# A change to a kernel

A Trainium2 kernel in raw Bass. Each change is traced through the code before it is run; then its result is given, and at the end why.

## The inputs

From the reference program:

~~~python
kernel_name = 'mk_conv_seq_d2_conv_nhwc256_r4_a34858'
~~~

The reference program's inputs, by name, type and shape:

~~~text
x: float32 [16, 16, 16, 64]
L0_conv_w_theta: float32 [64, 8]
L0_conv_w_phi: float32 [64, 8]
L0_conv_w_g: float32 [64, 32]
L0_conv_w_o: float32 [32, 64]
L0_conv_b_o: float32 [64]
L0_conv_sigma: float32 []
L1_conv_W_in: float32 [256, 64]
L1_conv_conv_w: float32 [128, 1, 4]
L1_conv_conv_b: float32 [128]
L1_conv_W_x: float32 [48, 128]
L1_conv_W_dt: float32 [128, 16]
L1_conv_b_dt: float32 [128]
L1_conv_A_log: float32 [128, 16]
L1_conv_Dp: float32 [128]
L1_conv_W_out: float32 [64, 128]
L1_conv_rms_w1: float32 [64]
L1_conv_rms_wf: float32 [64]
L1_conv_ln_w: float32 [64]
L1_conv_ln_b: float32 [64]
~~~

## The kernel

This version passes the check below. Parts that the changes do not touch are left out, as marked.

~~~python
import concourse.bass as bass
from concourse import mybir
from contextlib import ExitStack
F32 = mybir.dt.float32
BF16 = mybir.dt.bfloat16
ALU = mybir.AluOpType
ACT = mybir.ActivationFunctionType
AX = mybir.AxisListType
IMAGES, SIDE, C = 16, 16, 64
L = SIDE * SIDE
POOLED = L // 4
KEY, VAL = C // 8, C // 2
I = 2 * C
N = 16
R = 16
TAPS = 4
DIRS = 4
T = DIRS * L
HALF = T // 2
CHUNKS = L // 128
PADDED = L + 4
EPS = 1e-5
COPIES = 3
SPLIT_ROWS = 32 * COPIES
C_ROW = SPLIT_ROWS
A_RING, H_RING, C_RING = 4, 8, 4
LAG = 3
EXP_LN, SILU = "natural_log_exp_and_others", "silu_and_others"
THETA, PHI, G = 0, 32, 64
class Image:
    def __init__(self, pair, offset):
        self.pair, self.offset = pair, offset
        self.num = 2 * pair + offset
        self.buf = offset % 2
    def __add__(self, d):
        return Image(self.pair, self.offset + d)
def at_least(eng, sem, value):
    if not isinstance(value, int) or value > 0:
        eng.wait_ge(sem, value)
def all_at_least(eng, *waits):
    values = [v if isinstance(v, int) else eng.snap(eng.to_reg(v)) for _, v in waits]
    for (sem, _), value in zip(waits, values):
        at_least(eng, sem, value)
def build(nc, a, out):
    ctx = ExitStack()
    with ctx:
        def sb(name, shape, dt=F32):
            return ctx.enter_context(nc.sbuf_tensor(name, shape, dt))
        def ps(name, shape):
            return ctx.enter_context(nc.psum_tensor(name, shape, F32))
        def sem(name):
            return ctx.enter_context(nc.semaphore(name))
        ident = sb("ident", [128, 128])
# ... lines 54 to 61 left out
        w_conv = sb("w_conv", [128, 2, I])
# ... lines 63 to 66 left out
        diag_d = sb("diag_d", [I, I])
# ... lines 68 to 70 left out
        w_bc = sb("w_bc", [I, C_ROW + N])
# ... lines 72 to 97 left out
        x2 = [sb(f"x2_{q}", [128, L]) for q in range(2)]
# ... lines 99 to 102 left out
        xpad = sb("xpad", [128, DIRS, PADDED])
        u = [sb(f"u_{q}", [I, T]) for q in range(2)]
        gate = [sb(f"gate_{q}", [I, L]) for q in range(2)]
        x2l = [sb(f"x2l_{q}", [128, CHUNKS * C]) for q in range(2)]
# ... lines 107 to 139 left out
        ps_y = ps("ps_y", [128, T])
        ps_w = ps("ps_w", [128, T])
        w0, w1 = ps_w[:, 0:HALF], ps_w[:, HALF:T]
        c_dram = [nc.dram_tensor(f"c_dram_{q}", [N, T], F32, kind="Internal").ap() for q in range(2)]
# ... lines 144 to 151 left out
        qkv_done = sem("qkv_done")
# ... lines 153 to 168 left out
        padded = sem("padded")
        conv_done = sem("conv_done")
# ... lines 171 to 183 left out
        bc_mm = sem("bc_mm")
        hi_done = sem("hi_done")
        c_rows_done = sem("c_rows_done")
# ... lines 187 to 189 left out
        lo_done = sem("lo_done")
        c_stored = sem("c_stored")
        x2l_ps = sem("x2l_ps")
        x2l_done = sem("x2l_done")
# ... lines 194 to 202 left out
        hid_done = sem("hid_done")
# ... lines 204 to 226 left out
        def grid(view):
            return view.rearrange("p (h w) -> p h w", h=SIDE)
# ... lines 229 to 260 left out
        N_LOADS = len(loads) + len(gapped_loads)
        block = ctx.enter_context(nc.Block())
        def program(eng, setup, attend, project, steps, finish):
            setup()
            first = Image(0, 0)
            for part in attend(first):
                part()
            for part in project(first):
                part()
            for part in attend(first + 1):
                part()
            steps(first, None, first + 1, first + 2)
            steps(first + 1, first, first + 2, first + 3)
            with eng.Fori(0, (IMAGES - 4) // 2) as pair:
                for offset in (2, 3):
                    b = Image(pair, offset)
                    steps(b, b + -1, b + 1, b + 2)
            last = Image(0, IMAGES - 1)
            steps(last + -1, last + -2, last, None)
            steps(last, last + -1, None, None)
            for part in finish(last):
                part()
        @block.sync
        def _(sp):
            def setup():
                for dst, src in loads:
                    sp.dma_start(dst, src).then_inc(weights_in, 16)
                sp.wait_ge(gaps_zeroed, 2)
                for dst, src in gapped_loads:
                    sp.dma_start(dst, src).then_inc(weights_in, 16)
            def load_x(j):
                all_at_least(sp, (xb_done, j.num), (qkv_done, j.num))
                sp.wait_ge(weights_ready, 1)
                for half in range(2):
                    sp.dma_start(xt[C * half:C * half + C, :], a["x_t"][j.num, :, :]).then_inc(x_loaded, 16)
            def store_c(j):
                all_at_least(sp, (c_rows_done, j.num + 1), (products, N * (j.num - 1)))
                sp.dma_start(c_dram[j.buf], c_rows[C_ROW:C_ROW + N, :]).then_inc(c_stored, 16)
            def load_c(b, n):
                stored_c = [(c_stored, 16 * (b.num + 1))] if n == 0 else []
                all_at_least(sp, *stored_c, (products, N * b.num + n - C_RING + 1))
                sp.dma_start(c_all[n % C_RING][:, :], c_dram[b.buf][n, :].partition_broadcast(128)
                             ).then_inc(c_loaded[n % C_RING], 16)
            def store_out(j):
                sp.wait_ge(ofin_done, j.num + 1)
                sp.wait_ge(weights_ready, 1)
                sp.dma_start(out[j.num, :, :].rearrange("(k p) c -> p k c", p=128), ofin[:, :, :]
                             ).then_inc(stored, 16)
            def attend(j):
                return [lambda: load_x(j)]
            def project(j):
                return [lambda: store_c(j)]
            def finish(j):
                return [lambda: store_out(j)]
            def steps(b, done, coming, later):
                for n in range(N):
                    load_c(b, n)
                    if n == 8 and later:
                        load_x(later)
                    if n == 14 and coming:
                        store_c(coming)
                    if n == 15 and done:
                        store_out(done)
            program(sp, setup, attend, project, steps, finish)
            sp.wait_ge(stored, 16 * IMAGES)
        @block.tensor
        def _(pe):
            mm = nc.tensor.matmul
            def setup():
                pe.wait_ge(weights_in, 16 * N_LOADS)
                mm(w0[:, 0:I], w_x_dt[:, :], w_dt[:, :], start=True, stop=True).then_inc(step_w_done, 1)
                pe.wait_ge(weights_ready, 1)
            def qkv(j):
                pe.wait_ge(x_loaded, 32 * (j.num + 1))
                at_least(pe, lo_done, j.num)
                mm(w0[:, 0:L], w_qkv[:, :], xt[:, :], start=True, stop=True).then_inc(qkv_done, 1)
            def scores(j):
                pe.wait_ge(pooled_done, j.num + 1)
                for k in range(CHUNKS):
                    mm(w0[:, POOLED * k:POOLED * (k + 1)], theta[:, 128 * k:128 * (k + 1)], phi_p[:, :],
                       start=True, stop=True)
                mm(w0[0:POOLED, 2 * C:4 * C], g_p[:, :], w_o2[:, :], start=True, stop=True
                   ).then_inc(scores_done, 1)
            def attn_turn(j):
                pe.wait_ge(attn_done, j.num + 1)
                pe.wait_ge(gw_done, j.num + 1)
                for k in range(CHUNKS):
                    last = mm(w0[0:POOLED, 128 * k:128 * (k + 1)], attn[:, k, :], ident[:, :], start=True, stop=True)
                last.then_inc(attn_t_ps, 1)
            def attn_out(j):
                pe.wait_ge(attn_t_done, j.num + 1)
                pe.wait_ge(gw_done, j.num + 1)
                mm(w0[:, L:2 * L], gw[:, :], attn_t[:, :], start=True, stop=True).then_inc(o_done, 1)
            def x2_turn(j):
                pe.wait_ge(x2_done, j.num + 1)
                for k in range(CHUNKS):
                    last = mm(w0[:, L + C * k:L + C * (k + 1)], x2[j.buf][0:C, 128 * k:128 * (k + 1)], ident[0:C, 0:C],
                              start=True, stop=True)
                last.then_inc(x2l_ps, 1)
            def mean_square(j):
                pe.wait_ge(x2sq_done, j.num + 1)
                mm(w0[:, 0:L], mean_w[:, :], x2sq[:, :], start=True, stop=True).then_inc(ms_done, 1)
            def conv(j, half):
                pe.wait_ge(padded, 2 * DIRS * j.num + DIRS * (half + 1))
                if half == 0:
                    pe.wait_ge(x2l_done, j.num + 1)
                else:
                    at_least(pe, hid_done, j.num - 1)
                for tap2 in range(2):
                    mm(ps_w[:, HALF * half:HALF * (half + 1)], w_conv[:, tap2, :],
                       xpad[:, 2 * half:2 * half + 2, 2 * tap2:2 * tap2 + L],
                       start=(tap2 == 0), stop=(tap2 == 1)).then_inc(conv_done, 1)
            def gate_proj(j):
                pe.wait_ge(u_done, 2 * j.num + 1)
                mm(w0[:, 0:L], w_gate[:, :], xn[j.buf][:, :], start=True, stop=True).then_inc(gate_mm, 1)
            def step_proj(j):
                pe.wait_ge(gate_done, j.num + 1)
                pe.wait_ge(u_done, 2 * (j.num + 1))
                for half in range(2):
                    last = mm(ps_w[:, HALF * half:HALF * (half + 1)], w_step[:, :],
                              u[j.buf][:, HALF * half:HALF * (half + 1)], start=True, stop=True)
                last.then_inc(step_mm, 1)
            def bc_proj(j):
                pe.wait_ge(relx_done, j.num + 1)
                for half in range(2):
                    last = mm(ps_w[0:C_ROW + N, HALF * half:HALF * (half + 1)], w_bc[:, :],
                              u[j.buf][:, HALF * half:HALF * (half + 1)], start=True, stop=True)
                last.then_inc(bc_mm, 1)
            def b_rest(j, level):
                rows = 32 * (COPIES - level)
                pe.wait_ge(hi_done if level == 1 else mid_done, j.num + 1)
                for half in range(2):
                    last = mm(ps_w[0:rows, HALF * half:HALF * (half + 1)], neg_ident[0:SPLIT_ROWS, 0:rows],
                              b_parts[j.buf][:, HALF * half:HALF * (half + 1)], start=False, stop=True,
                              skip_group_check=True)
                last.then_inc(rest1_mm if level == 1 else rest2_mm, 1)
            def out_proj(j):
                pe.wait_ge(yg_done, DIRS * (j.num + 1))
                if j.offset < IMAGES - 1:
                    pe.wait_ge(lo_done, j.num + 2)
                at_least(pe, hid_done, j.num)
                for d in range(DIRS):
                    for k in range(CHUNKS):
                        m = CHUNKS * d + k
                        last = mm(w1[:, C * m:C * (m + 1)], yg[:, d, 128 * k:128 * (k + 1)], w_out[:, :],
                                  start=True, stop=True)
                last.then_inc(out_mm, 1)
            def spread_b(b, n):
                if n == 0:
                    pe.wait_ge(lo_done, b.num + 1)
                at_least(pe, scans, N * b.num + n - 1)
                for half in range(2):
                    last = mm(ps_b[n % 2][:, HALF * half:HALF * (half + 1)], pick_b[:, n, :],
                              b_parts[b.buf][:, HALF * half:HALF * (half + 1)], start=True, stop=True)
                last.then_inc(b_all_done, 1)
            def skip(b):
                for half in range(2):
                    mm(ps_y[:, HALF * half:HALF * (half + 1)], diag_d[:, :],
                       u[b.buf][:, HALF * half:HALF * (half + 1)], start=False, stop=False)
            def sum_state(b, n):
                pe.wait_ge(products, N * b.num + n + 1)
                if n == 0:
                    at_least(pe, yg_done, DIRS * b.num)
                for half in range(2):
                    last = mm(ps_y[:, HALF * half:HALF * (half + 1)], ident[:, :],
                              state[n % H_RING][:, HALF * half:HALF * (half + 1)],
                              start=(n == 0), stop=(n == N - 1))
                last.then_inc(sums, 1)
            def attend(j):
                return [lambda: qkv(j)]
            def project(j):
                return [lambda g=g: g(j) for g in (scores, attn_turn, attn_out, x2_turn, mean_square)] + [
                    lambda: conv(j, 0), lambda: conv(j, 1), lambda: gate_proj(j), lambda: step_proj(j),
                    lambda: bc_proj(j), lambda: b_rest(j, 1), lambda: b_rest(j, 2)]
            def finish(j):
                return [lambda n=n: sum_state(j, n) for n in range(N - LAG, N)] + [lambda: out_proj(j)]
            def steps(b, done, coming, later):
                spread_b(b, 0)
                for n in range(N):
                    if n < N - 1:
                        spread_b(b, n + 1)
                    if n > LAG:
                        sum_state(b, n - LAG)
                    elif n < LAG and done:
                        sum_state(done, N - LAG + n)
                    if n == 0 and coming:
                        scores(coming)
                    if n == 2 and coming:
                        attn_turn(coming)
                    if n == 3 and coming:
                        attn_out(coming)
                    if n == LAG:
                        sum_state(b, 0)
                    if n == 4 and done:
                        out_proj(done)
                    if n == 5 and coming:
                        x2_turn(coming)
                        mean_square(coming)
                    if n == 6:
                        skip(b)
                    if n in (7, 8) and coming:
                        conv(coming, n - 7)
                    if n == 9 and coming:
                        gate_proj(coming)
                    if n == 10 and coming:
                        step_proj(coming)
                    if n == 11 and coming:
                        bc_proj(coming)
                    if n == 13 and coming:
                        b_rest(coming, 1)
                    if n == 14 and coming:
                        b_rest(coming, 2)
                    if n == 15 and later:
                        qkv(later)
            program(pe, setup, attend, project, steps, finish)
        @block.scalar
        def _(act):
            f = nc.scalar.activation
            def setup():
                act.wait_ge(weights_in, 16 * N_LOADS)
# ... lines 481 to 483 left out
            def add_bias(j):
                act.wait_ge(x_loaded, 32 * (j.num + 1))
                at_least(act, x2_done, j.num)
                f(xb[:, :], xt[:, :], ACT.Identity, bias=sigma_b[:, :]).then_inc(xb_done, 1)
            def softmax_exp(j):
                act.wait_ge(nmax_done, j.num + 1)
                at_least(act, attn_done, j.num)
                for k in range(CHUNKS):
                    last = f(esc[:, k, :], w0[:, POOLED * k:POOLED * (k + 1)], ACT.Exp, bias=nmax[:, k:k + 1],
                             accum_out=esum[:, k:k + 1])
                last.then_inc(esc_done, 1)
            def attn_copy(j):
                act.wait_ge(attn_t_ps, j.num + 1)
                at_least(act, o_done, j.num)
                f(attn_t[:, :], w0[0:POOLED, 0:L], ACT.Copy).then_inc(attn_t_done, 1)
            def square(j):
                act.wait_ge(x2_done, j.num + 1)
                at_least(act, ms_done, j.num)
                f(x2sq[:, :], x2[j.buf][0:C, :], ACT.Square).then_inc(x2sq_done, 1)
            def rms_inverse(j):
                act.wait_ge(ms_done, j.num + 1)
                f(ln1[:, :], w0[:, 0:L], ACT.Ln, bias=eps[:, :]).then_inc(ln1_done, 1)
                at_least(act, xn_done, j.num)
                act.wait_ge(ln1_done, j.num + 1)
                f(rinv1[:, :], ln1[:, :], ACT.Exp, scale=-0.5).then_inc(rinv1_done, 1)
            def pad(j):
                act.wait_ge(xn_done, j.num + 1)
                at_least(act, conv_done, 4 * j.num)
                for d in range(DIRS):
                    f(grid(xpad[0:C, d, 3:3 + L]), ordered(xn[j.buf][0:C, :], d), ACT.Copy).then_inc(padded, 1)
                    f(grid(xpad[C:, d, 2:2 + L]), ordered(xn[j.buf][C:, :], d), ACT.Copy).then_inc(padded, 1)
            def conv_silu(j):
                act.preload_act_table_set(SILU)
                act.wait_ge(conv_done, 4 * j.num + 2)
                at_least(act, sums, N * (j.num - 1))
                at_least(act, du_done, j.num - 1)
                f(u[j.buf][:, 0:HALF], w0, ACT.Silu, bias=conv_b[:, :]).then_inc(u_done, 1)
                act.wait_ge(conv_done, 4 * (j.num + 1))
                f(u[j.buf][:, HALF:T], w1, ACT.Silu, bias=conv_b[:, :]).then_inc(u_done, 1)
            def gate_silu(j):
                act.wait_ge(gate_mm, j.num + 1)
                at_least(act, yg_done, DIRS * (j.num - 1))
                f(gate[j.buf][:, :], w0[:, 0:L], ACT.Silu).then_inc(gate_done, 1)
                act.preload_act_table_set(EXP_LN)
            def softplus_in(j):
                act.wait_ge(step_mm, j.num + 1)
                f(absx[:, :], ps_w[:, :], ACT.Abs, bias=b_dt[:, :]).then_inc(absx_done, 1)
                at_least(act, soft_done, j.num)
                f(relx[:, :], ps_w[:, :], ACT.Relu, bias=b_dt[:, :]).then_inc(relx_done, 1)
            def softplus_exp(j):
                act.wait_ge(absx_done, j.num + 1)
                at_least(act, rest_done, j.num)
                f(expx[:, :], absx[:, :], ACT.Exp, scale=-1.0).then_inc(expx_done, 1)
                act.wait_ge(expx_done, j.num + 1)
                f(onex[:, :], expx[:, :], ACT.Identity, bias=one[:, :]).then_inc(onex_done, 1)
            def softplus_ln(j):
                act.wait_ge(onex_done, j.num + 1)
                f(lnx[:, :], onex[:, :], ACT.Ln).then_inc(lnx_done, 1)
            def b_hi(j):
                act.wait_ge(bc_mm, j.num + 1)
                at_least(act, b_all_done, N * (j.num - 1))
                f(b_parts[j.buf][:, :], ps_w[0:SPLIT_ROWS, :], ACT.Copy).then_inc(hi_done, 1)
            def c_copy(j):
                act.wait_ge(bc_mm, j.num + 1)
                at_least(act, c_stored, 16 * j.num)
                f(c_rows[C_ROW:C_ROW + N, :], ps_w[C_ROW:C_ROW + N, :], ACT.Copy).then_inc(c_rows_done, 1)
            def b_mid(j):
                act.wait_ge(rest1_mm, j.num + 1)
                f(b_parts[j.buf][0:64, :], ps_w[0:64, :], ACT.Copy).then_inc(mid_done, 1)
            def b_lo(j):
                act.wait_ge(rest2_mm, j.num + 1)
                f(b_parts[j.buf][0:32, :], ps_w[0:32, :], ACT.Copy).then_inc(lo_done, 1)
            def decays(b, n):
                if n == 0:
                    act.wait_ge(step_done, b.num + 1)
                at_least(act, scans, N * b.num + n - A_RING + 1)
                f(decay[n % A_RING][:, :, 1:L], step[b.buf][:, :].rearrange("p (d t) -> p d t", d=DIRS)[:, :, 1:L],
                  ACT.Exp, scale=a_neg[:, n:n + 1]).then_inc(decay_done, 1)
            def hid_inverse(j):
                act.wait_ge(hid_done, j.num + 1)
                at_least(act, hln_done, j.num)
                for d in range(DIRS):
                    for k in range(CHUNKS):
                        m = CHUNKS * d + k
                        last = f(hidsq[:, m, :], hid[:, d, C * k:C * (k + 1)], ACT.Square, accum_out=hsum[:, m:m + 1])
                last.then_inc(hsum_done, 1)
                act.wait_ge(hsum_done, j.num + 1)
                f(hln[:, :], hsum[:, :], ACT.Ln, bias=eps[:, :], scale=1.0 / C).then_inc(hln_done, 1)
                act.wait_ge(hln_done, j.num + 1)
                at_least(act, hnorm_done, j.num)
                f(hinv[:, :], hln[:, :], ACT.Exp, scale=-0.5).then_inc(hinv_done, 1)
            def out_inverse(j):
                act.wait_ge(ovar_done, j.num + 1)
                f(oln[:, :], ovar[:, :], ACT.Ln, bias=eps[:, :], scale=1.0 / C).then_inc(oln_done, 1)
                act.wait_ge(oln_done, j.num + 1)
                at_least(act, onorm_done, j.num)
                f(oinv[:, :], oln[:, :], ACT.Exp, scale=-0.5).then_inc(oinv_done, 1)
            def attend(j):
                return []
            def project(j):
                return [lambda g=g: g(j) for g in (
                    add_bias, softmax_exp, attn_copy, square, rms_inverse, pad, conv_silu, gate_silu, softplus_in,
                    softplus_exp, b_hi, c_copy, softplus_ln, b_mid, b_lo)]
            def finish(j):
                return [lambda g=g: g(j) for g in (hid_inverse, out_inverse)]
            def steps(b, done, coming, later):
                for n in range(N):
                    decays(b, n)
                    if n == 3 and coming:
                        add_bias(coming)
                        softmax_exp(coming)
                    if n == 4 and coming:
                        attn_copy(coming)
                    if n == 6 and coming:
                        square(coming)
                    if n == 6 and done:
                        hid_inverse(done)
                    if n == 7 and coming:
                        rms_inverse(coming)
                    if n == 8 and coming:
                        pad(coming)
                    if n == 11 and coming:
                        conv_silu(coming)
                        gate_silu(coming)
                    if n == 12 and done:
                        out_inverse(done)
                    if n == 13 and coming:
                        softplus_in(coming)
                        softplus_exp(coming)
                        b_hi(coming)
                        softplus_ln(coming)
                    if n == 14 and coming:
                        c_copy(coming)
                        b_mid(coming)
                    if n == 15 and coming:
                        b_lo(coming)
            program(act, setup, attend, project, steps, finish)
        @block.gpsimd
        def _(pool):
            tt = nc.gpsimd.tensor_tensor
            def setup():
                nc.gpsimd.memset(w_bc[:, :], 0.0).then_inc(gaps_zeroed, 1)
                nc.gpsimd.memset(xpad[:, :, :], 0.0).then_inc(zeroed, 1)
                for r in range(A_RING):
                    nc.gpsimd.memset(decay[r][:, :, 0:1], 0.0).then_inc(zeroed, 1)
                pool.wait_ge(weights_ready, 1)
            def soft_sum(j):
                pool.wait_ge(lnx_done, j.num + 1)
                pool.wait_ge(relx_done, j.num + 1)
                at_least(pool, step_done, j.num)
                tt(soft[:, :], lnx[:, :], relx[:, :], ALU.add).then_inc(soft_done, 1)
            def soft_add(j):
                pool.wait_ge(soft_done, j.num + 1)
                pool.wait_ge(rest_done, j.num + 1)
                at_least(pool, decay_done, N * (j.num - 1))
                at_least(pool, du_done, j.num - 1)
                tt(step[j.buf][:, :], soft[:, :], lost[:, :], ALU.add).then_inc(step_done, 1)
            def product(b, n):
                pool.wait_ge(scans, N * b.num + n + 1)
                pool.wait_ge(c_loaded[n % C_RING], 16 * ((N // C_RING) * b.num + n // C_RING + 1))
                tt(state[n % H_RING][:, :], state[n % H_RING][:, :], c_all[n % C_RING][:, :], ALU.mult
                   ).then_inc(products, 1)
            def hid_norm(j):
                pool.wait_ge(hinv_done, j.num + 1)
                at_least(pool, osum_done, j.num)
                h8 = hid[:, :, :].rearrange("p d (k c) -> p (d k) c", c=C)
                tt(hnorm[:, :, :], h8, hinv[:, :].unsqueeze(2).broadcast_to([128, DIRS * CHUNKS, C]), ALU.mult
                   ).then_inc(hnorm_done, 1)
            def out_average(j):
                pool.wait_ge(osum_done, j.num + 1)
                at_least(pool, ocen_done, j.num)
                tt(oavg[:, :, :], osum[:, :, :], wf4_rows[:, :].unsqueeze(1).broadcast_to([128, CHUNKS, C]), ALU.mult
                   ).then_inc(oavg_done, 1)
            def out_square(j):
                pool.wait_ge(ocen_done, j.num + 1)
                at_least(pool, ovar_done, j.num)
                tt(osq[:, :, :], ocen[:, :, :], ocen[:, :, :], ALU.mult).then_inc(osq_done, 1)
# ... lines 661 to 671 left out
            def attend(j):
                return []
            def project(j):
                return [lambda g=g: g(j) for g in (soft_sum, soft_add)]
            def finish(j):
                return [lambda g=g: g(j) for g in (hid_norm, out_average, out_square, out_norm)]
            def steps(b, done, coming, later):
                for n in range(N):
                    product(b, n)
                    if n == 7 and done:
                        hid_norm(done)
                    if n == 8 and done:
                        out_average(done)
                    if n == 9 and done:
                        out_square(done)
                    if n == 11 and done:
                        out_norm(done)
                    if n == 12 and coming:
                        soft_sum(coming)
                    if n == 13 and coming:
                        soft_add(coming)
            program(pool, setup, attend, project, steps, finish)
        @block.vector
        def _(dve):
            v = nc.vector
            def setup():
                v.memset(mean_w[:, :], 1.0 / C).then_inc(zeroed, 1)
# ... lines 699 to 715 left out
                dve.wait_ge(zeroed, A_RING + 5)
                v.tensor_copy(w_step[:, :], w0[:, 0:I]).then_inc(weights_ready, 1)
                dve.wait_ge(weights_ready, 1)
            def pool2x2(dst, src):
# ... lines 720 to 722 left out
            def pooling(j):
                dve.wait_ge(qkv_done, j.num + 1)
                at_least(dve, scores_done, j.num)
                pool2x2(phi_p[:, :], w0[PHI:PHI + KEY, 0:L])
                pool2x2(g_p[:, :], w0[G:G + VAL, 0:L])
                v.tensor_copy(theta[:, :], w0[THETA:THETA + KEY, 0:L]).then_inc(pooled_done, 1)
            def row_max(j):
                dve.wait_ge(scores_done, j.num + 1)
                at_least(dve, o_done, j.num)
                v.tensor_copy(gw[:, :], w0[0:POOLED, 2 * C:4 * C]).then_inc(gw_done, 1)
                at_least(dve, esc_done, j.num)
                v.tensor_reduce(nmax[:, :], w0[:, 0:CHUNKS * POOLED].rearrange("p (k m) -> p k m", k=CHUNKS), AX.X,
                                ALU.max, negate=True).then_inc(nmax_done, 1)
            def attn_norm(j):
                dve.wait_ge(esc_done, j.num + 1)
                v.reciprocal(erec[:, :], esum[:, :]).then_inc(erec_done, 1)
                dve.wait_ge(erec_done, j.num + 1)
                at_least(dve, attn_t_ps, j.num)
                v.tensor_tensor(attn[:, :, :], esc[:, :, :], erec[:, :].unsqueeze(2).broadcast_to([128, CHUNKS, POOLED]),
                                ALU.mult).then_inc(attn_done, 1)
            def residual(j):
                dve.wait_ge(o_done, j.num + 1)
                dve.wait_ge(xb_done, j.num + 1)
                at_least(dve, x2l_ps, j.num - 1)
                v.scalar_tensor_tensor(x2[j.buf][:, :], w0[:, L:2 * L], sigma[:, :], xb[:, :], ALU.mult, ALU.add
                                       ).then_inc(x2_done, 1)
            def rms(j):
                dve.wait_ge(rinv1_done, j.num + 1)
                dve.wait_ge(x2_done, j.num + 1)
                at_least(dve, gate_mm, j.num - 1)
                at_least(dve, padded, 2 * DIRS * (j.num - 1))
                v.tensor_tensor(xn[j.buf][:, :], x2[j.buf][:, :], rinv1[:, :], ALU.mult).then_inc(xn_done, 1)
            def soft_rest(j):
                dve.wait_ge(onex_done, j.num + 1)
                at_least(dve, step_done, j.num)
                v.scalar_tensor_tensor(lost[:, :], onex[:, :], 1.0, expx[:, :], ALU.subtract, ALU.subtract, reverse1=True
                                       ).then_inc(rest_done, 1)
            def scan_weight(j):
                dve.wait_ge(step_done, j.num + 1)
                dve.wait_ge(u_done, 2 * (j.num + 1))
                at_least(dve, input_done, N * (j.num - 1))
                v.tensor_tensor(du[j.buf][:, :], step[j.buf][:, :], u[j.buf][:, :], ALU.mult).then_inc(du_done, 1)
            def x2_copy(j):
                dve.wait_ge(x2l_ps, j.num + 1)
                at_least(dve, hid_done, j.num - 1)
                v.tensor_copy(x2l[j.buf][:, :], w0[:, L:L + CHUNKS * C]).then_inc(x2l_done, 1)
            def scan(b, n):
                if n == 0:
                    dve.wait_ge(du_done, b.num + 1)
                dve.wait_ge(b_all_done, N * b.num + n + 1)
                v.tensor_tensor(ps_b[n % 2][:, :], du[b.buf][:, :], ps_b[n % 2][:, :], ALU.mult
                                ).then_inc(input_done, 1)
                dve.wait_ge(input_done, N * b.num + n + 1)
                dve.wait_ge(decay_done, N * b.num + n + 1)
                at_least(dve, sums, N * b.num + n - H_RING + 1)
                v.tensor_tensor_scan(state[n % H_RING][:, :], decay[n % A_RING][:, :, :].rearrange("p d t -> p (d t)"),
                                     ps_b[n % 2][:, :], 0.0, ALU.mult, ALU.add).then_inc(scans, 1)
            def gated(j):
                dve.wait_ge(sums, N * (j.num + 1))
                dve.wait_ge(gate_done, j.num + 1)
                at_least(dve, out_mm, j.num)
                for d in range(DIRS):
                    v.tensor_tensor(grid(yg[:, d, :]), ordered(ps_y[:, L * d:L * (d + 1)], d), grid(gate[j.buf][:, :]),
                                    ALU.mult).then_inc(yg_done, 1)
            def hidden(j):
                dve.wait_ge(out_mm, j.num + 1)
                dve.wait_ge(x2l_done, j.num + 1)
                at_least(dve, hnorm_done, j.num)
                v.tensor_tensor(hid[:, :, :], w1.rearrange("p (d x) -> p d x", d=DIRS),
                                x2l[j.buf][:, :].unsqueeze(1).broadcast_to([128, DIRS, CHUNKS * C]), ALU.add
                                ).then_inc(hid_done, 1)
            def dir_sum(j):
                dve.wait_ge(hnorm_done, j.num + 1)
                at_least(dve, oavg_done, j.num)
                v.tensor_reduce(osum[:, :, :].rearrange("p k c -> p (k c)"),
                                hnorm[:, :, :].rearrange("p (d k) c -> p (k c) d", d=DIRS), AX.X, ALU.add
                                ).then_inc(osum_done, 1)
            def centre(j):
                dve.wait_ge(oavg_done, j.num + 1)
                v.tensor_reduce(omean[:, :], oavg[:, :, :], AX.X, ALU.add).then_inc(omean_done, 1)
                dve.wait_ge(omean_done, j.num + 1)
                at_least(dve, onorm_done, j.num)
                v.scalar_tensor_tensor(ocen[:, :, :], omean[:, :].unsqueeze(2).broadcast_to([128, CHUNKS, C]), -1.0 / C,
                                       oavg[:, :, :], ALU.mult, ALU.add).then_inc(ocen_done, 1)
            def variance(j):
                dve.wait_ge(osq_done, j.num + 1)
                at_least(dve, oln_done, j.num)
                v.tensor_reduce(ovar[:, :], osq[:, :, :], AX.X, ALU.add).then_inc(ovar_done, 1)
            def attend(j):
                return []
            def project(j):
                return [lambda g=g: g(j) for g in (pooling, row_max, attn_norm, residual, rms, x2_copy, soft_rest,
                                                   scan_weight)]
            def finish(j):
                return [lambda g=g: g(j) for g in (gated, hidden, dir_sum, centre, variance)]
            def steps(b, done, coming, later):
                for n in range(N):
                    scan(b, n)
                    if n == 0 and coming:
                        pooling(coming)
                    if n == 1 and coming:
                        row_max(coming)
                    if n == 2 and coming:
                        attn_norm(coming)
                    if n == 3 and done:
                        gated(done)
                    if n == 4 and coming:
                        residual(coming)
                    if n == 5 and done:
                        hidden(done)
                    if n == 6 and coming:
                        rms(coming)
                        x2_copy(coming)
                    if n == 8 and done:
                        dir_sum(done)
                    if n == 9 and done:
                        centre(done)
                    if n == 10 and done:
                        variance(done)
                    if n == 13 and coming:
                        soft_rest(coming)
                    if n == 15 and coming:
                        scan_weight(coming)
            program(dve, setup, attend, project, steps, finish)
def kernel(x, L0_conv_w_theta, L0_conv_w_phi, L0_conv_w_g, L0_conv_w_o, L0_conv_b_o, L0_conv_sigma, L1_conv_W_in,
           L1_conv_conv_w, L1_conv_conv_b, L1_conv_W_x, L1_conv_W_dt, L1_conv_b_dt, L1_conv_A_log, L1_conv_Dp,
           L1_conv_W_out, L1_conv_rms_w1, L1_conv_rms_wf, L1_conv_ln_w, L1_conv_ln_b):
    import numpy as np
    import concourse.bacc as bacc
    from concourse.bass_utils import run_bass_kernel_spmd
    x = np.asarray(x)
    arrays = {
# ... lines 855 to 863 left out
        "onehot": np.tile(np.eye(32, N, dtype=np.float32), (COPIES, 1)),
# ... lines 865 to 867 left out
    aps = {name: nc.dram_tensor(f"in_{name}", v.shape, mybir.dt.from_np(v.dtype), kind="ExternalInput").ap()
           for name, v in arrays.items()}
    out = nc.dram_tensor("out", (IMAGES, L, C), F32, kind="ExternalOutput").ap()
# ... lines 871 to 874 left out
~~~

## The check

Each version is built for the chip and then run in the instruction-level simulator with its race detector on. The run must end, and the outputs must be finite and agree with the reference within bounds. A version can fail by a data race, a semaphore race, a deadlock, NaN or inf, wrong values, a read of memory that it has not written, or a refusal by the build. The simulator fills memory that was never written with NaN and refuses most reads of bytes that still belong to an earlier tile.

## Change 1, to the kernel above

~~~diff
--- before.py
+++ after.py
@@ -24,7 +24,9 @@
 SPLIT_ROWS = 32 * COPIES
 C_ROW = SPLIT_ROWS
 A_RING, H_RING, C_RING = 4, 8, 4
-LAG = 3
+SUM_BEFORE = {6: (1,), 8: (3,), 9: (4,), 13: (8, 9), 15: (12,)}
+SUM_AFTER = {2: (0,), 6: (2,), 9: (5,), 10: (6,), 11: (7,), 13: (10,), 14: (11,)}
+SUM_NEXT = {0: (13,), 1: (14, 15)}
 EXP_LN, SILU = "natural_log_exp_and_others", "silu_and_others"
 THETA, PHI, G = 0, 32, 64
 class Image:
@@ -317,7 +319,7 @@
                     load_c(b, n)
                     if n == 8 and later:
                         load_x(later)
-                    if n == 14 and coming:
+                    if n == 15 and coming:
                         store_c(coming)
                     if n == 15 and done:
                         store_out(done)
@@ -360,16 +362,16 @@
             def mean_square(j):
                 pe.wait_ge(x2sq_done, j.num + 1)
                 mm(w0[:, 0:L], mean_w[:, :], x2sq[:, :], start=True, stop=True).then_inc(ms_done, 1)
-            def conv(j, half):
-                pe.wait_ge(padded, 2 * DIRS * j.num + DIRS * (half + 1))
-                if half == 0:
-                    pe.wait_ge(x2l_done, j.num + 1)
-                else:
-                    at_least(pe, hid_done, j.num - 1)
-                for tap2 in range(2):
-                    mm(ps_w[:, HALF * half:HALF * (half + 1)], w_conv[:, tap2, :],
-                       xpad[:, 2 * half:2 * half + 2, 2 * tap2:2 * tap2 + L],
-                       start=(tap2 == 0), stop=(tap2 == 1)).then_inc(conv_done, 1)
+            def conv(j, half, tap2):
+                if tap2 == 0:
+                    pe.wait_ge(padded, 2 * DIRS * j.num + DIRS * (half + 1))
+                    if half == 0:
+                        pe.wait_ge(x2l_done, j.num + 1)
+                    else:
+                        at_least(pe, hid_done, j.num - 1)
+                mm(ps_w[:, HALF * half:HALF * (half + 1)], w_conv[:, tap2, :],
+                   xpad[:, 2 * half:2 * half + 2, 2 * tap2:2 * tap2 + L],
+                   start=(tap2 == 0), stop=(tap2 == 1)).then_inc(conv_done, 1)
             def gate_proj(j):
                 pe.wait_ge(u_done, 2 * j.num + 1)
                 mm(w0[:, 0:L], w_gate[:, :], xn[j.buf][:, :], start=True, stop=True).then_inc(gate_mm, 1)
@@ -380,12 +382,10 @@
                     last = mm(ps_w[:, HALF * half:HALF * (half + 1)], w_step[:, :],
                               u[j.buf][:, HALF * half:HALF * (half + 1)], start=True, stop=True)
                 last.then_inc(step_mm, 1)
-            def bc_proj(j):
+            def bc_proj(j, half):
                 pe.wait_ge(relx_done, j.num + 1)
-                for half in range(2):
-                    last = mm(ps_w[0:C_ROW + N, HALF * half:HALF * (half + 1)], w_bc[:, :],
-                              u[j.buf][:, HALF * half:HALF * (half + 1)], start=True, stop=True)
-                last.then_inc(bc_mm, 1)
+                mm(ps_w[0:C_ROW + N, HALF * half:HALF * (half + 1)], w_bc[:, :],
+                   u[j.buf][:, HALF * half:HALF * (half + 1)], start=True, stop=True).then_inc(bc_mm, 1)
             def b_rest(j, level):
                 rows = 32 * (COPIES - level)
                 pe.wait_ge(hi_done if level == 1 else mid_done, j.num + 1)
@@ -413,10 +413,9 @@
                     last = mm(ps_b[n % 2][:, HALF * half:HALF * (half + 1)], pick_b[:, n, :],
                               b_parts[b.buf][:, HALF * half:HALF * (half + 1)], start=True, stop=True)
                 last.then_inc(b_all_done, 1)
-            def skip(b):
-                for half in range(2):
-                    mm(ps_y[:, HALF * half:HALF * (half + 1)], diag_d[:, :],
-                       u[b.buf][:, HALF * half:HALF * (half + 1)], start=False, stop=False)
+            def skip(b, half):
+                mm(ps_y[:, HALF * half:HALF * (half + 1)], diag_d[:, :],
+                   u[b.buf][:, HALF * half:HALF * (half + 1)], start=False, stop=False)
             def sum_state(b, n):
                 pe.wait_ge(products, N * b.num + n + 1)
                 if n == 0:
@@ -427,51 +426,63 @@
                               start=(n == 0), stop=(n == N - 1))
                 last.then_inc(sums, 1)
             def attend(j):
-                return [lambda: qkv(j)]
+                parts = [lambda g=g: g(j) for g in (qkv, scores, attn_turn, attn_out)]
+                return parts if j.offset == 0 else [lambda: spread_b(j + -1, 0)] + parts
             def project(j):
-                return [lambda g=g: g(j) for g in (scores, attn_turn, attn_out, x2_turn, mean_square)] + [
-                    lambda: conv(j, 0), lambda: conv(j, 1), lambda: gate_proj(j), lambda: step_proj(j),
-                    lambda: bc_proj(j), lambda: b_rest(j, 1), lambda: b_rest(j, 2)]
+                return [lambda: x2_turn(j), lambda: mean_square(j),
+                        lambda: conv(j, 0, 0), lambda: conv(j, 0, 1), lambda: conv(j, 1, 0), lambda: conv(j, 1, 1),
+                        lambda: gate_proj(j), lambda: step_proj(j), lambda: bc_proj(j, 0), lambda: bc_proj(j, 1),
+                        lambda: b_rest(j, 1), lambda: b_rest(j, 2)]
             def finish(j):
-                return [lambda n=n: sum_state(j, n) for n in range(N - LAG, N)] + [lambda: out_proj(j)]
+                return [lambda k=k: sum_state(j, k) for n in (0, 1) for k in SUM_NEXT[n]] + [lambda: out_proj(j)]
             def steps(b, done, coming, later):
-                spread_b(b, 0)
                 for n in range(N):
+                    if done:
+                        for k in SUM_NEXT.get(n, ()):
+                            sum_state(done, k)
+                    for k in SUM_BEFORE.get(n, ()):
+                        sum_state(b, k)
+                    if n == 0 and coming:
+                        x2_turn(coming)
+                        mean_square(coming)
+                    if n == 1 and coming:
+                        conv(coming, 0, 0)
+                    if n == 2 and done:
+                        out_proj(done)
+                    if n == 3 and coming:
+                        conv(coming, 0, 1)
+                    if n == 4 and coming:
+                        conv(coming, 1, 0)
+                    if n == 5 and coming:
+                        gate_proj(coming)
+                    if n == 6 and coming:
+                        step_proj(coming)
+                    if n in (8, 9) and coming:
+                        bc_proj(coming, n - 8)
+                    if n == 11 and coming:
+                        b_rest(coming, 2)
+                    if n == 13 and later:
+                        scores(later)
                     if n < N - 1:
                         spread_b(b, n + 1)
-                    if n > LAG:
-                        sum_state(b, n - LAG)
-                    elif n < LAG and done:
-                        sum_state(done, N - LAG + n)
-                    if n == 0 and coming:
-                        scores(coming)
-                    if n == 2 and coming:
-                        attn_turn(coming)
-                    if n == 3 and coming:
-                        attn_out(coming)
-                    if n == LAG:
-                        sum_state(b, 0)
-                    if n == 4 and done:
-                        out_proj(done)
-                    if n == 5 and coming:
-                        x2_turn(coming)
-                        mean_square(coming)
-                    if n == 6:
-                        skip(b)
-                    if n in (7, 8) and coming:
-                        conv(coming, n - 7)
+                    for k in SUM_AFTER.get(n, ()):
+                        sum_state(b, k)
+                    if n == 4 and coming:
+                        conv(coming, 1, 1)
+                    if n == 4:
+                        skip(b, 0)
                     if n == 9 and coming:
-                        gate_proj(coming)
-                    if n == 10 and coming:
-                        step_proj(coming)
-                    if n == 11 and coming:
-                        bc_proj(coming)
-                    if n == 13 and coming:
                         b_rest(coming, 1)
-                    if n == 14 and coming:
-                        b_rest(coming, 2)
+                    if n == 11 and later:
+                        qkv(later)
+                    if n == 13:
+                        skip(b, 1)
+                    if n == 14 and later:
+                        attn_turn(later)
                     if n == 15 and later:
-                        qkv(later)
+                        attn_out(later)
+                    if n == 15 and coming:
+                        spread_b(coming, 0)
             program(pe, setup, attend, project, steps, finish)
         @block.scalar
         def _(act):
@@ -540,11 +551,11 @@
                 act.wait_ge(onex_done, j.num + 1)
                 f(lnx[:, :], onex[:, :], ACT.Ln).then_inc(lnx_done, 1)
             def b_hi(j):
-                act.wait_ge(bc_mm, j.num + 1)
+                act.wait_ge(bc_mm, 2 * (j.num + 1))
                 at_least(act, b_all_done, N * (j.num - 1))
                 f(b_parts[j.buf][:, :], ps_w[0:SPLIT_ROWS, :], ACT.Copy).then_inc(hi_done, 1)
             def c_copy(j):
-                act.wait_ge(bc_mm, j.num + 1)
+                act.wait_ge(bc_mm, 2 * (j.num + 1))
                 at_least(act, c_stored, 16 * j.num)
                 f(c_rows[C_ROW:C_ROW + N, :], ps_w[C_ROW:C_ROW + N, :], ACT.Copy).then_inc(c_rows_done, 1)
             def b_mid(j):
@@ -583,40 +594,41 @@
             def project(j):
                 return [lambda g=g: g(j) for g in (
                     add_bias, softmax_exp, attn_copy, square, rms_inverse, pad, conv_silu, gate_silu, softplus_in,
-                    softplus_exp, b_hi, c_copy, softplus_ln, b_mid, b_lo)]
+                    softplus_exp, b_hi, softplus_ln, b_mid, b_lo, c_copy)]
             def finish(j):
                 return [lambda g=g: g(j) for g in (hid_inverse, out_inverse)]
             def steps(b, done, coming, later):
                 for n in range(N):
                     decays(b, n)
-                    if n == 3 and coming:
+                    if n == 1 and coming:
                         add_bias(coming)
                         softmax_exp(coming)
-                    if n == 4 and coming:
+                    if n == 2 and coming:
                         attn_copy(coming)
-                    if n == 6 and coming:
                         square(coming)
+                        rms_inverse(coming)
+                    if n == 3 and coming:
+                        pad(coming)
                     if n == 6 and done:
                         hid_inverse(done)
-                    if n == 7 and coming:
-                        rms_inverse(coming)
-                    if n == 8 and coming:
-                        pad(coming)
-                    if n == 11 and coming:
+                    if n == 6 and coming:
                         conv_silu(coming)
                         gate_silu(coming)
-                    if n == 12 and done:
-                        out_inverse(done)
-                    if n == 13 and coming:
+                    if n == 7 and coming:
                         softplus_in(coming)
+                    if n == 8 and coming:
                         softplus_exp(coming)
+                    if n == 11 and coming:
                         b_hi(coming)
                         softplus_ln(coming)
+                    if n == 13 and coming:
+                        b_mid(coming)
                     if n == 14 and coming:
+                        b_lo(coming)
+                    if n == 15 and coming:
                         c_copy(coming)
-                        b_mid(coming)
-                    if n == 15 and coming:
-                        b_lo(coming)
+                    if n == 15 and done:
+                        out_inverse(done)
             program(act, setup, attend, project, steps, finish)
         @block.gpsimd
         def _(pool):
@@ -678,18 +690,18 @@
             def steps(b, done, coming, later):
                 for n in range(N):
                     product(b, n)
-                    if n == 7 and done:
+                    if n == 2 and done:
                         hid_norm(done)
-                    if n == 8 and done:
+                    if n == 4 and done:
                         out_average(done)
-                    if n == 9 and done:
+                    if n == 9 and coming:
+                        soft_sum(coming)
+                    if n == 10 and done:
                         out_square(done)
-                    if n == 11 and done:
+                    if n == 10 and coming:
+                        soft_add(coming)
+                    if n == 13 and done:
                         out_norm(done)
-                    if n == 12 and coming:
-                        soft_sum(coming)
-                    if n == 13 and coming:
-                        soft_add(coming)
             program(pool, setup, attend, project, steps, finish)
         @block.vector
         def _(dve):
@@ -809,9 +821,9 @@
                 at_least(dve, oln_done, j.num)
                 v.tensor_reduce(ovar[:, :], osq[:, :, :], AX.X, ALU.add).then_inc(ovar_done, 1)
             def attend(j):
-                return []
+                return [lambda g=g: g(j) for g in (pooling, row_max, attn_norm, residual)]
             def project(j):
-                return [lambda g=g: g(j) for g in (pooling, row_max, attn_norm, residual, rms, x2_copy, soft_rest,
+                return [lambda g=g: g(j) for g in (rms, x2_copy, soft_rest,
                                                    scan_weight)]
             def finish(j):
                 return [lambda g=g: g(j) for g in (gated, hidden, dir_sum, centre, variance)]
@@ -819,30 +831,30 @@
                 for n in range(N):
                     scan(b, n)
                     if n == 0 and coming:
-                        pooling(coming)
-                    if n == 1 and coming:
-                        row_max(coming)
-                    if n == 2 and coming:
-                        attn_norm(coming)
-                    if n == 3 and done:
-                        gated(done)
-                    if n == 4 and coming:
-                        residual(coming)
-                    if n == 5 and done:
-                        hidden(done)
-                    if n == 6 and coming:
                         rms(coming)
                         x2_copy(coming)
-                    if n == 8 and done:
+                    if n == 1 and done:
+                        gated(done)
+                    if n == 2 and done:
+                        hidden(done)
+                    if n == 5 and done:
                         dir_sum(done)
-                    if n == 9 and done:
+                    if n == 10 and done:
                         centre(done)
-                    if n == 10 and done:
+                    if n == 11 and coming:
+                        soft_rest(coming)
+                    if n == 12 and done:
                         variance(done)
-                    if n == 13 and coming:
-                        soft_rest(coming)
-                    if n == 15 and coming:
+                    if n == 12 and later:
+                        pooling(later)
+                    if n == 13 and later:
+                        row_max(later)
+                    if n == 14 and later:
+                        attn_norm(later)
+                    if n == 14 and coming:
                         scan_weight(coming)
+                    if n == 15 and later:
+                        residual(later)
             program(dve, setup, attend, project, steps, finish)
 def kernel(x, L0_conv_w_theta, L0_conv_w_phi, L0_conv_w_g, L0_conv_w_o, L0_conv_b_o, L0_conv_sigma, L1_conv_W_in,
            L1_conv_conv_w, L1_conv_conv_b, L1_conv_W_x, L1_conv_W_dt, L1_conv_b_dt, L1_conv_A_log, L1_conv_Dp,
~~~

### Trace

1. The hunks, in order.
- `LAG` goes. `SUM_BEFORE`, `SUM_AFTER` and `SUM_NEXT` now place `sum_state` (`state` ring, `ps_y`, `sums`).
- Sync: `store_c(coming)` moves from n=14 to n=15.
- PE: `conv` is split by `tap2`, `bc_proj` by half (`bc_mm` now 2 per image) and `skip` by half.
- PE: `attend` and `project` are regrouped, `steps` is reordered, and the attention matmuls of `later` run one image earlier.
- ACT: `b_hi` and `c_copy` wait for `2 * (j.num + 1)`. `c_copy` moves behind `b_lo` in both `project` and `steps` (n=15). Other parts move.
- Pool: post-processing and softplus sums move.
- DVE: `pooling`, `row_max`, `attn_norm` and `residual` go to `attend` and to `later` at n=12 to 15. Others move.

2. Is the order of sums whole? Within one image it is 0 (n=2 after), 1 and 2 (n=6), 3 (n=8), 4 and 5 (n=9), 6, 7, 8 and 9 (n=13 before), 10, 11, 12 (n=15), then 13, 14, 15 in the next image. All sixteen appear once and ascending, so `start=(n == 0)` and `stop=(n == N - 1)` fit. The halves of `skip` come at n=4 and n=13, after sum 0 and before sum 15, with `start=False`. Each ps_y half is 512 fp32, one bank, so accumulation holds.

3. Does the state ring stall? `scan(b, n)` waits `sums` ≥ 16b + n − 7. Scan 8 needs sum 0 (PE n=2), scan 12 needs sums 0..4 (n=9), scan 15 needs sums 0..7 (n=11), and scan (b+1, 0) needs sum 8 (n=13). `spread_b(b, n+1)` waits only for scan n−1. Each sum stands early enough in PE order, so no cycle appears.

4. Do the split counts agree? `bc_proj` increments once per half; image 0 gives 2 and image 1 gives 4, matching `2 * (j.num + 1)`. `conv` still makes four increments per image, and waits once per half at `tap2 == 0`. `conv_silu` waits 4j+2 and then 4(j+1). These counts close.

5. Is there a deadlock around the moved attention? DVE at n=14 runs `attn_norm(later)`, which needs `esc_done` from ACT's next image at n=1. ACT must pass `decays(b+1, 1)`, which waits `scans` ≥ 16b+14, i.e. scan (b, 13); DVE has issued that already. `decays(b+1, 0)` also needs `step_done` of b+1, from Pool n=10 after DVE's `soft_rest` at n=11. `attn_copy` follows `decays(b+1, 2)`, needing scan (b, 14), also earlier. `residual(later)` at n=15 then gets `o_done` from PE n=15. No cycle.

6. The mid-image chain: PE n=11 `b_rest(coming, 2)` waits `mid_done` from ACT n=13, whose `decays(b, 13)` needs scan (b, 9). Spread 9 was issued at PE n=8 and sum 1 at n=6, so it completes. Pool n=2 `hid_norm(done)` waits for ACT n=6 `hid_inverse`, needing scan (b, 2) and `hidden(done)` at DVE n=2, which needs `out_proj(done)` at PE n=2. That also runs through.

7. Who frees `ps_w` for the early `qkv(later)`? The write is `mm(w0[:, 0:L], w_qkv[:, :], xt[:, :], start=True, ...)`: bank w0, all 128 partitions, columns 0..255. Its waits are `pe.wait_ge(x_loaded, 32 * (j.num + 1))` and `at_least(pe, lo_done, j.num)`. The readers of the previous contents are `b_hi`, `b_mid`, `b_lo` and `c_copy`, the last reading `ps_w[C_ROW:C_ROW + N, :]`, partitions 96..111, columns 0..1023. In the old code ACT ran `c_copy` before `b_mid` and `b_lo`, so `lo_done` followed it on ACT's strict FIFO. Now `c_copy` runs after `b_lo`, so `lo_done` no longer covers it. The question is whether another wait does.

8. First trip, image 0 into image 1: in `program`, Sync runs `load_x(0)`, then `store_c(0)`, which waits `c_rows_done` ≥ 1, then `load_x(1)`. `qkv(1)` waits `x_loaded` ≥ 64, which needs both loads of image 1, issued after that wait. So `c_copy(0)` is ordered before `qkv(1)`. This one closes by the Sync order.

9. Next trip, `steps(first, None, first+1, first+2)`: b=0, coming=1, later=2. Sync issues `load_x(2)` at n=8 and `store_c(1)` at n=15, so `x_loaded` ≥ 96 says nothing of `c_rows_done` ≥ 2. `qkv(2)` on PE at n=11 waits `lo_done` ≥ 2, set by `b_lo(1)` at ACT n=14. ACT then runs `decays(0, 15)`, and only then `c_copy(1)`. No PE wait names `c_rows_done` or `c_stored` anywhere.

10. Could the opposite direction be ordered? `c_copy(1)` waits `bc_mm` ≥ 4 (PE n=9), `c_stored` ≥ 16 and, through `decays(0, 15)`, `scans` ≥ 12. Scan (0, 11) rests on `spread_b(0, 11)`, issued at PE n=10, ahead of `qkv(2)`. Nothing places the read after `qkv(2)` either. The two are unordered, on the same bank and the fourth quadrant (partitions 96..111).

11. What happens in time: once `lo_done` reaches 2, PE may start `qkv(2)` at once, while ACT still has a `decays` of 4 × 255 elements before the copy. So the matmul tends to overwrite columns 0..255 of the C rows first. The copied rows are then what that matmul wrote for direction 0, which would also make the output wrong. The Trainium skill's page on PSUM says that a TensorE write and a ScalarE read of one bank and quadrant must be kept apart, and that the hardware does not arbitrate.

12. The middle trips repeat this: with b=2, `qkv(4)` waits `lo_done` ≥ 4, and `c_copy(3)` follows `b_lo(3)`. `scores(later)` at n=13 writes `w0[:, 0:128]` over 128 partitions too (`theta` slices of 128 columns), waiting only `pooled_done`. It adds a second unordered writer. The last `steps` has no `later`, so nothing is hit there.

13. Other moved reads of ps_w, briefly. `x2_copy(coming)` reads w0 columns 256..383, and `conv(coming, 0, 0)` waits `x2l_done`; closed. `conv(coming, 1, 0)` overwrites w1 after `hid_done` ≥ b, which is `hidden(done)`; closed. `out_proj(done)` writes w1 at n=2 after `lo_done` ≥ b+1; image b's `c_copy` also reads w1, but PE reaches this only after the previous image's later `attn_out(later)`, whose `attn_t_done` comes from ACT behind that `c_copy`; closed. Some bodies (`setup`, `ordered`, `out_norm`, `pool2x2`) are left out and do not bear on the finding.

14. Weighing: no deadlock or count fault was found. The one fault, certain by the ordering on every schedule, is `qkv(later)` against `c_copy(coming)` on w0, partitions 96..111, first for image 2 against image 1. Wrong C rows would follow from it, but the race detector should object at the access itself. The forecast is a data race.

Verdict before the run: it fails with a data race (chance of passing: 4 in 100).

### Result

The version failed with a data race.

~~~text
PsumBankConflict: PSUM bank conflict (core 0): Activation READ(ps_w) and the earlier PE WRITE(ps_w) both use PSUM bank 6, partitions 96-127, and nothing orders them: the earlier instruction is PE instruction #91 and engine Activation is only synchronized with PE instructions through #86.
Prior Instruction I-680 :  PE Matmult wait:S[lo_done]>=2 out=[dt.float32@ps_w_set:[[1024, 128], [1, 256]]] in=[dt.float32@xt_set:[[256, 128], [1, 256]], dt.float32@w_qkv_set:[[128, 128], [1, 128]]] start_tensor_calc=True stop_tensor_calc=True tile_size=(128, 128) tile_position=(0, 0)  update:S[qkv_done]++1
Current Instruction I-1714 : ACT Activation wait:S[c_stored]>=16 out=[dt.float32@c_rows_set+98304:[[1024, 16], [1, 1024]]] in=[dt.float32@ps_w_set+98304:[[1024, 16], [1, 1024]], 0, 1, 0] func=ActivationFunctionType.Copy  update:S[c_rows_done]++1
~~~

## Trying a fix

Step 9: PE's I-680, `qkv(2)` after `lo_done` ≥ 2, against ACT's I-1714, `c_copy(1)`, bank 6, partitions 96-127; `qkv` needs `c_rows_done`. Another ordering slip: DVE's n=0 `x2_copy(coming)` waits for `hid_done` from `hidden(done)`, its own n=2; PE's `conv(coming, 0, 0)` precedes `out_proj(done)`.

~~~diff
--- before.py
+++ after.py
@@ -336,4 +336,5 @@
                 pe.wait_ge(x_loaded, 32 * (j.num + 1))
                 at_least(pe, lo_done, j.num)
+                at_least(pe, c_rows_done, j.num)
                 mm(w0[:, 0:L], w_qkv[:, :], xt[:, :], start=True, stop=True).then_inc(qkv_done, 1)
             def scores(j):
@@ -446,8 +447,8 @@
                         x2_turn(coming)
                         mean_square(coming)
-                    if n == 1 and coming:
-                        conv(coming, 0, 0)
                     if n == 2 and done:
                         out_proj(done)
+                    if n == 2 and coming:
+                        conv(coming, 0, 0)
                     if n == 3 and coming:
                         conv(coming, 0, 1)
@@ -833,9 +834,10 @@
                     if n == 0 and coming:
                         rms(coming)
-                        x2_copy(coming)
                     if n == 1 and done:
                         gated(done)
                     if n == 2 and done:
                         hidden(done)
+                    if n == 2 and coming:
+                        x2_copy(coming)
                     if n == 5 and done:
                         dir_sum(done)
~~~

`qkv` now follows the C-row copy. Of the scans, that copy needs only those up to scan (b, 11), whose spread is issued at PE n=10, and the matmuls behind its other waits and `b_lo`'s also stand ahead of `qkv(later)`, so the wait closes no cycle. From image 2 on, `x2_copy` would have waited for a later DVE instruction; now `out_proj`, `hidden`, `x2_copy` and `conv` run in that order, and `x2l` is reused only after its read. Left-out bodies, likely `out_norm` above all, and a third hidden ordering fault remain the risks. Chance of passing: 86 in 100.

The patched version passed the check.

The pass confirms the patched order under simulator and race detector, not on a chip. It cures the race; the run did not test the `x2_copy` hunks alone, and no run showed their deadlock. Given up: `qkv(later)` can no longer overlap `decays(b, 15)` and `c_copy(coming)`, and `x2_copy` and the first `conv` part come later. By the code, running `c_copy` between `b_mid` and `b_lo` would let `lo_done` cover the C read again; no run tried that order.

## Why change 1 failed

The rule that decides the reported fault is that two engines may not use one PSUM bank and quadrant at once, reads included. It stands in the message and on the Trainium skill's PSUM page. Before the change, ACT's FIFO put `c_copy` ahead of `b_lo`, so `lo_done` covered both. By that page colliding reads on a chip mostly get wrong data.

The code holds a second fault, which the first run ended too early to show. A wait cannot be met by an increment that stands later in the same engine's queue. In `steps(first + 1, ...)` the copy of image 2 waits `hid_done` ≥ 1, but only `hidden(0)`, two slots later on DVE, supplies it.

Dropping that wait would not help: images 0 and 2 share `x2l[0]`, which `hidden(0)` has yet to read. The old order, `hidden` at n=5 and `x2_copy` at n=6, kept both rules. PE had to change as well, because the first `conv` part waits for `x2l_done` ahead of the `out_proj` that `hidden` needs.

The trace in hindsight. The forecast of a data race was right, and steps 7, 9 and 10 decided it.

The search for deadlocks was not sound. Step 6 says of `hidden(done)` at DVE n=2 "That also runs through", but DVE is already stopped at n=0 by `x2_copy`. Step 13 checks only `x2l_done` behind that copy, not the `hid_done` wait in front of it, and step 14's "no deadlock or count fault was found" rests on that gap.

Step 13 is also false for the last image: "PE reaches this only after the previous image's later `attn_out(later)`". `steps(last + -1, last + -2, last, None)` has no `later`. There `yg_done` closes it: `gated` follows scan (15, 1), whose decay ACT issues after `c_copy(15)`.

The second writer in step 12, `scores(later)`, is real by the code but not named by the message; in the patched version it follows the new `qkv` wait through `pooled_done`. Step 11's timing was a guess, though the message does report the write as the earlier instruction.

To carry over. When a reordering moves a PSUM read behind the instruction whose semaphore a later matmul into that bank waits on, check that this wait, or another chain of waits, still covers every reader of the bank and quadrant. For every moved part, check too that the increments it waits for do not stand behind it in its own queue, nor in another queue behind an instruction that waits for it.
